# A change to a kernel

A Trainium2 kernel in Tile. Each change is traced through the code before it is run; then its result is given, and at the end why.

## The inputs

From the reference program:

~~~python
kernel_name = 'mk_macaron_d2_jaxref_r4_8c5c6d'
~~~

The reference program's inputs, by name, type and shape:

~~~text
L0_attn_x: float32 [8, 512, 256]
L0_attn_wq: float32 [256, 256]
L0_attn_wk: float32 [256, 256]
L0_attn_wv: float32 [256, 256]
L0_attn_in_proj_w: float32 [768, 256]
L0_attn_in_proj_b: float32 [768]
L0_attn_out_w: float32 [256, 256]
L0_attn_out_b: float32 [256]
L0_ffn_Wg: float32 [256, 8]
L0_ffn_W1: float32 [8, 256, 1024]
L0_ffn_b1: float32 [8, 1024]
L0_ffn_W2: float32 [8, 1024, 256]
L0_ffn_b2: float32 [8, 256]
L1_attn_w_q: float32 [16, 256, 64]
L1_attn_w_k: float32 [16, 256, 64]
L1_attn_w_v: float32 [16, 256, 64]
L1_attn_w_o: float32 [1024, 256]
L1_ffn_gate_w: float32 [16, 256]
L1_ffn_w1: float32 [16, 256, 128]
L1_ffn_w2: float32 [16, 128, 256]
L1_ffn_w3: float32 [16, 256, 128]
L1_ffn_ws1: float32 [256, 256]
L1_ffn_ws2: float32 [256, 256]
L1_ffn_ws3: float32 [256, 256]
~~~

## The kernel

This version passes the check below. Parts that the changes do not touch are left out, as marked.

~~~python
from contextlib import ExitStack
import numpy as np
import concourse.bass as bass
import concourse.tile as tile
from concourse import mybir
from concourse.masks import make_identity
F32 = mybir.dt.float32
BF16 = mybir.dt.bfloat16
I32 = mybir.dt.int32
AF = mybir.ActivationFunctionType
ALU = mybir.AluOpType
AX = mybir.AxisListType
# ... lines 13 to 16 left out
B, S, D = 8, 512, 256
NT = B * S
TT = NT // P
DC = D // P
QT = S // P
# ... lines 22 to 28 left out
NEG = -1.0e30
# ... lines 30 to 33 left out
CH = 512
def bc(ap, axis, n):
    shape = list(ap.shape)
    shape.insert(axis, n)
    return ap.unsqueeze(axis).to_broadcast(shape)
def slot_tiles(t):
    return (t * P * TOPK + E1 * (P - 1)) // P
class Kernel:
    def __init__(self, ctx, tc, w):
# ... lines 43 to 48 left out
        self.x = resid.tile([P, TT, D], F32, name="x")
        x_in = w["x"].rearrange("(t p) d -> p t d", p=P)
        for g in range(TT // QT):
# ... lines 52 to 70 left out
        self.bands = const.tile([P, 2, TT // 2], F32, name="bands")
        nc.vector.tensor_copy(self.bands, iota_i[:, 0:TT].rearrange("p (j c) -> p c j", c=2))
# ... lines 73 to 110 left out
    def clear(self, zero, part, parts):
        for t in PARTS:
            rows = self.slots_d[t].rearrange("(j p) d -> p j d", p=P)
            a, b = slot_tiles(t) * part // parts, slot_tiles(t) * (part + 1) // parts
            self.nc.sync.dma_start(out=rows[:, a:b, :], in_=bc(zero, 1, b - a))
    def ln_tiles(self, pool):
        return pool.tile([P, TT, 2], F32, name="mv"), pool.tile([P, TT], F32, name="rstd")
    def ln_stats(self, pool):
        stats = self.ln_tiles(pool)
        for t in range(0, TT, 8):
            self.ln_range(pool, stats, t, 8)
        return stats
    def ln_range(self, pool, stats, t0, n):
        for t in range(t0, t0 + n):
            self.ln_mean(pool, stats, t)
        self.ln_rest(pool, stats, t0, n, self.ln_root(pool, stats, t0, n))
# ... lines 127 to 130 left out
    def ln_root(self, pool, stats, t0, n):
        y = pool.tile([P, n], F32, name=f"y{n}", bufs=2)
        self.nc.vector.tensor_scalar(y, stats[0][:, t0 : t0 + n, 1], EPS, None, ALU.add)
        self.nc.scalar.activation(y, y, AF.Sqrt)
        return y
    def ln_guess(self, pool, stats, t0, n):
# ... lines 137 to 140 left out
        nc.vector.tensor_scalar(v, stats[0][:, t0 : t0 + n, 1], EPS, None, ALU.add)
# ... lines 142 to 145 left out
        for i in range(3):
# ... lines 147 to 149 left out
            new = stats[1][:, t0 : t0 + n] if i == 2 else small("y", bufs=2)
            nc.vector.scalar_tensor_tensor(new, u, 1.5, y, ALU.add, ALU.mult)
            y = new
    def ln_rest(self, pool, stats, t0, n, y):
        nc = self.nc
        mv, rstd = stats
        ts = slice(t0, t0 + n)
        nc.vector.reciprocal(y, y)
# ... lines 158 to 162 left out
    def ln_apply(self, stats, g, xn, xnT, psum, tag, bufs):
        nc = self.nc
        mv, rstd = stats
        for i in range(QT):
            t = g * QT + i
            nc.vector.tensor_scalar(
                xn[:, i, :], self.x[:, t, :], mv[:, t, 0:1], rstd[:, t : t + 1],
                ALU.subtract, ALU.mult,
            )
        for c in range(DC):
            tp = psum.tile([P, CH], F32, name="tp", tag=tag, bufs=bufs)
            for i in range(QT):
                nc.tensor.transpose(tp[:, i * P : i * P + P], xn[:, i, c * P : c * P + P], self.ident)
            self.evict(xnT[:, c, :], tp, c)
    def evict(self, out, in_, n):
        if n % 2:
            self.nc.scalar.copy(out, in_)
        else:
            self.nc.vector.tensor_copy(out, in_)
    def ffn0(self, n, front):
        with ExitStack() as ctx:
            E = mybir.EngineType
            with self.tc.manual_schedule(engines={E.PE, E.DVE, E.Activation, E.Pool}):
                self._ffn0(ctx, n, front)
    def _ffn0(self, ctx, n, front):
        nc, tc, w = self.nc, self.tc, self.w
        pool = ctx.enter_context(tc.tile_pool(name=f"f0_{n}", bufs=1))
        work = ctx.enter_context(tc.tile_pool(name=f"f0w_{n}", bufs=2))
        psum = ctx.enter_context(tc.tile_pool(name=f"f0p_{n}", bufs=2, space=PSUM))
        WD = D + E0
        xn_d, acc_d = front.xn_d, front.acc_d
        acc_rows = acc_d.rearrange("(t p) d -> p t d", p=P)
        J = TT // 2
        b1 = pool.tile([P, E0, FC], F32, name="b1")
        nc.sync.dma_start(out=b1, in_=w["b1"].rearrange("p (e c) -> p e c", e=E0))
        def weights(e):
            w1 = work.tile([P, DC, FF], F32, name="w1")
            nc.sync.dma_start(out=w1, in_=w["W1"][e].rearrange("(c p) f -> p c f", p=P))
            w2 = work.tile([P, FC, D], F32, name="w2")
# ... lines 202 to 217 stand in the diff
                if g % 2 == 0:
                    front.moments(g + 1, min(2, TT // QT - 1 - g))
                front.columns(g, 0, bank)
                front.columns(g, 1, bank)
                if g + 1 < TT // QT:
                    front.rows(g + 1)
                front.thin(g, bank)
# ... lines 225 to 236 stand in the diff
        b2 = pool.tile([P, E0, D], F32, name="b2")
        nc.sync.dma_start(
            out=b2.rearrange("p e d -> p (e d)"),
            in_=w["b2"].rearrange("e d -> (e d)").unsqueeze(0).to_broadcast([P, E0 * D]),
        )
        M = 15
        sp = psum.tile([P, 2, P], F32, name="sp", tag="tp")
        for c in range(2):
            nc.tensor.transpose(sp[:, c, :], s[:, c].rearrange("p e j -> p (e j)"), self.ident)
        bits = sp.rearrange("p c k -> p (c k)").bitcast(I32)
        high_i = pool.tile([P, D], I32, name="high_i")
        nc.vector.tensor_scalar(high_i, bits, M, None, ALU.arith_shift_right)
        high = pool.tile([P, D], F32, name="high")
        nc.vector.tensor_copy(high, high_i)
        low_i = pool.tile([P, D], I32, name="low_i")
        low = pool.tile([P, D], F32, name="low")
        junk = pool.tile([P, D], F32, name="junk")
        other = pool.tile([P, D], F32, name="other")
        def total(out, weights, r):
            nc.tensor.matmul(out, lhsT=weights, rhs=r, start=True, stop=True)
        def search(vals, between):
            at, found = self.marks[:, 0, :], None
            for b in range(ROUNDS):
                size = float((DIGITS + 1) ** (ROUNDS - 1 - b))
                r = work.tile([P, COUNTED], BF16, name="r", bufs=2)
                ra = work.tile([P, DIGITS - COUNTED], BF16, name="ra", bufs=2)
                for j in range(COUNTED, DIGITS):
                    nc.scalar.activation(
                        other, vals, AF.Sign, bias=at[:, j : j + 1], scale=-1.0,
                        accum_out=ra[:, j - COUNTED : j - COUNTED + 1],
# ... lines 267 to 275 left out
                if b == 0:
                    between()
# ... lines 278 to 335 left out
        shape = [P, 2, E0, J]
        pos_i = pool.tile(shape, I32, name="pos_i")
        nc.vector.tensor_scalar(pos_i, pp, -1.0, None, ALU.add)
        part_i = pool.tile(shape, I32, name="part_i")
        nc.vector.tensor_scalar(part_i, pos_i, 7, None, ALU.arith_shift_right)
        hi = pool.tile(shape, F32, name="hi")
        nc.vector.tensor_copy(hi, part_i)
        part_j = pool.tile(shape, I32, name="part_j")
        nc.vector.tensor_scalar(part_j, pos_i, P - 1, None, ALU.bitwise_and)
        lo = pool.tile(shape, BF16, name="lo")
# ... lines 346 to 350 left out
        for i in range(2):
            t = pool.tile([P, 2, J, SW], BF16, name=f"two{i}")
            nc.gpsimd.memset(t, 0.0)
            twos.append(t)
        def indices(e):
# ... lines 356 to 365 left out
            for k in range(4):
# ... lines 367 to 371 left out
                los.append(lot)
# ... lines 373 to 408 left out
                tp = psum.tile([P, CH], F32, name="tp", tag="tp")
# ... lines 410 to 472 left out
    def attn0(self, front):
        E = mybir.EngineType
        with ExitStack() as ctx, self.tc.manual_schedule(engines={E.PE, E.DVE, E.Activation, E.Pool}):
            self._attn0(ctx, front)
    def _attn0(self, ctx, front):
        nc, tc, w = self.nc, self.tc, self.w
        pool = ctx.enter_context(tc.tile_pool(name="a0", bufs=1))
        work = ctx.enter_context(tc.tile_pool(name="a0w", bufs=2))
        psum = ctx.enter_context(tc.tile_pool(name="a0p", bufs=1, space=PSUM))
        NC = H0 // 4
        N = B * NC
        PAIRS = N // 2
        STEPS = 5
# ... lines 486 to 509 left out
        maskT = work.tile([P, CH], F32, name="raw")[:, :P]
# ... lines 511 to 520 left out
        for i in range(4):
            t = pool.tile([P, QT, 4, 32], F32, name=f"top{i}")
            nc.gpsimd.memset(t, 0.0)
            tops.append(t)
        wide = []
        for i in range(6):
# ... lines 527 to 530 left out
            wide.append((q, k))
        values = []
        for i in range(2):
            t = pool.tile([P, QT, H0, 32], F32, name=f"value{i}")
            nc.gpsimd.memset(t, 1.0)
            values.append(t)
        stats = self.ln_tiles(pool)
        seq, chunk = {}, {}
        def bank(shape, name):
            return psum.tile(shape, F32, name=name, tag="m", bufs=2)
        def normal(b):
            mv, rstd = stats
            st = seq[b] = {}
            xn = st["xn"] = work.tile([P, QT, D], F32, name="xn", bufs=1)
            st["xnT"] = work.tile([P, DC, CH], F32, name="xnT", bufs=1)
            for i in range(QT):
                t = b * QT + i
                nc.vector.tensor_scalar(
                    xn[:, i, :], self.x[:, t, :], mv[:, t, 0:1], rstd[:, t : t + 1],
                    ALU.subtract, ALU.mult,
                )
            rows = self.x[:, b * QT : b * QT + QT, :]
            nc.gpsimd.tensor_tensor(rows, rows, bc(bo, 1, QT), ALU.add)
        def turned(b, c):
            st = seq[b]
            tp = bank([P, CH], "tp")
            for i in range(QT):
                nc.tensor.transpose(tp[:, i * P : i * P + P], st["xn"][:, i, c * P : c * P + P], self.ident)
            nc.scalar.copy(st["xnT"][:, c, :], tp)
        def rope(b, n, c):
            st = seq[b]
            pp = bank([P, CH], "pp")
            for k in range(DC):
                nc.tensor.matmul(
                    pp, lhsT=first[n][:, k, c * P : c * P + P], rhs=st["xnT"][:, k, :],
                    start=(k == 0), stop=(k == DC - 1),
                )
            raw = work.tile([P, CH], F32, name="raw")
            nc.scalar.copy(raw, pp)
            xc = work.tile([P, CH], F32, name=f"xc{c}", bufs=1)
            nc.gpsimd.tensor_tensor(xc, raw, cos, ALU.mult)
            xs = work.tile([P, CH], F32, name=f"xs{c}", bufs=1)
            nc.gpsimd.tensor_tensor(xs, raw, sin, ALU.mult)
# ... lines 574 to 579 left out
        def value(b, half):
# ... lines 581 to 589 left out
            nc.scalar.copy(
                values[b % 2][:, 2 * half : 2 * half + 2, :, :HD0], pp.rearrange("p i (h d) -> p i h d", h=H0)
            )
        def sides(b, m, a):
# ... lines 594 to 601 left out
            nc.scalar.activation(
                t, pq, AF.Identity, bias=bqk[:, a, m : m + 1], scale=(1.0 / HD0**0.5, 1.0)[a]
# ... lines 604 to 612 left out
        def side(b, half):
# ... lines 614 to 619 left out
            nc.scalar.copy(oT, tp)
# ... lines 621 to 630 left out
        def top(p, i):
            a, b = 2 * p, 2 * p + 1
            segments = ([(a, 3)], [(a, 2), (a, 0)], [(a, 1), (b, 1)], [(b, 3)], [(b, 2), (b, 0)])[i]
            sps = [psum.tile([P, 2, CH], F32, name="sp", tag="s", bufs=3) for _ in range(2)]
            at, places = 0, []
            for n, qt in segments:
# ... lines 637 to 644 left out
                places.append((n, qt, at, wd))
                at += wd
            for h in range(4):
                for n, qt, at, wd in places:
                    junk = work.tile([P, CH], BF16, name="junk", bufs=1)
                    nc.vector.tensor_tensor_reduce(
                        out=junk[:, :wd], in0=sps[h // 2][:, h % 2, at : at + wd], in1=mask[:, S - wd :],
                        scale=1.0, scalar=NEG, op0=ALU.add, op1=ALU.max,
# ... lines 653 to 662 left out
        def exps(p, i):
            a, b = 2 * p, 2 * p + 1
            segments = ([(a, 0)], [(a, 1), (a, 3)], [(a, 2), (b, 2)], [(b, 0)], [(b, 1), (b, 3)])[i]
            sts = [psum.tile([P, 2, CH], F32, name="st", tag="s", bufs=3) for _ in range(2)]
# ... lines 667 to 687 left out
            for u in range(2):
                nc.scalar.activation(ex[:, 2 * u : 2 * u + 2, :at], sts[u][:, :, :at], AF.Exp)
        def products(n):
            b, c = divmod(n, NC)
            z = bank([P, CH], "z")
            for kt in range(QT):
                for h in range(4):
                    nc.tensor.matmul(
                        z[32 * h : 32 * h + 32, kt * P :], lhsT=values[b % 2][:, kt, 4 * c + h, :],
                        rhs=chunk[n]["ex", kt][:, h, :], start=(kt == 0), stop=(kt == QT - 1),
                    )
            zs = chunk[n]["zs"] = work.tile([P, CH], F32, name="zs", bufs=1)
            nc.scalar.copy(zs, z)
        def divide(n):
            b, c = divmod(n, NC)
            if c == 0:
                seq[b]["o"] = work.tile([P, QT, D], F32, name="o")
            tp = bank([P, CH], "tpz")
            for qt in range(QT):
                nc.tensor.transpose(
                    tp[:, qt * P : qt * P + P], chunk[n]["zs"][:, qt * P : qt * P + P], self.ident
                )
            tz = work.tile([P, QT, 4, 32], F32, name="tz", bufs=1)
            nc.scalar.copy(tz.rearrange("p q h d -> p (q h d)"), tp)
            rec = work.tile([P, QT, 4], F32, name="rec", bufs=3)
            nc.vector.reciprocal(rec, tz[:, :, :, HD0])
            nc.gpsimd.tensor_tensor(
                seq[b]["o"][:, :, 4 * c * HD0 : 4 * (c + 1) * HD0].rearrange("p q (h d) -> p q h d", h=4),
                tz[:, :, :, :HD0], bc(rec, 3, HD0), ALU.mult,
            )
        def strip():
            return bank([P, CH], "strip")
# ... lines 720 to 726 stand in the diff
        nc.vector.tensor_copy(bvw, bc(bv, 2, P))
        bp = bank([P, D], "bp")
        for c in range(DC):
            nc.tensor.matmul(bp, lhsT=bvw[:, c, :], rhs=wo[:, c, :], start=(c == 0), stop=(c == DC - 1))
        nc.vector.tensor_tensor(bo, bo, bp, ALU.add)
        normal(0)
        for c in range(DC):
            turned(0, c)
        for n in (1, 0):
            for c in range(DC):
                rope(0, n, c)
        self.ln_range(pool, stats, 8, 8)
        for c in range(DC):
            rope(0, 2, c)
        normal(1)
        for c in range(DC):
            turned(1, c)
        for a in (1, 0):
            sides(0, 0, a)
        self.ln_range(pool, stats, 16, 8)
        self.ln_range(pool, stats, 24, 8)
        begin = [
            lambda: sides(0, 1, 1), lambda: sides(0, 1, 0), lambda: value(0, 0), lambda: rope(1, 0, 0),
            lambda: rope(1, 0, 1),
        ]
        for i in range(STEPS):
            top(0, i)
            begin[i]()
            if i == 3:
                lower(0)
        for p in range(PAIRS):
            b, odd = divmod(p, 2)
            a, c = 2 * p, 2 * p + 1
            later = b + 1 < B
            slots = [[[], []] for _ in range(STEPS)]
            def put(i, s, what, *args, when=True):
                if when:
                    slots[i][s].append(lambda: what(*args))
            put(0, 1, lower, c)
            put(1, 0, products, a - 1, when=p > 0)
            put(2, 0, divide, a - 1, when=p > 0)
            put(3, 1, products, a)
            put(4, 0, lower, a + 2, when=p + 1 < PAIRS)
            put(4, 1, divide, a)
            if not odd:
                put(0, 0, rope, b + 1, 1, 0, when=later)
                put(0, 1, rope, b + 1, 1, 1, when=later)
                put(1, 1, value, b, 1)
                put(2, 0, rope, b + 1, 2, 0, when=later)
                put(2, 1, sides, b + 1, 0, 0, when=later)
                put(3, 0, sides, b + 1, 0, 1, when=later)
                put(4, 0, rope, b + 1, 2, 1, when=later)
                put(4, 1, side, b - 1, 0, when=b > 0)
            else:
                put(0, 0, out, b - 1, 0, when=b > 0)
                put(0, 1, side, b - 1, 1, when=b > 0)
                put(0, 1, sides, b + 1, 1, 0, when=later)
                put(1, 1, out, b - 1, 1, when=b > 0)
                put(2, 0, sides, b + 1, 1, 1, when=later)
                put(1, 1, normal, b + 2, when=b + 2 < B)
                put(2, 1, turned, b + 2, 0, when=b + 2 < B)
                put(2, 1, turned, b + 2, 1, when=b + 2 < B)
                put(3, 0, value, b + 1, 0, when=later)
                put(4, 0, rope, b + 2, 0, 0, when=b + 2 < B)
                put(4, 1, rope, b + 2, 0, 1, when=b + 2 < B)
            if odd and b > 0:
                put(2, 0, front.means, b - 1, 0)
                put(3, 0, front.means, b - 1, 2)
# ... lines 795 to 819 stand in the diff
        got = []
        for i, name in enumerate(("w_v", "w_q", "w_k", "w_o")):
            v = t[:, i, :].rearrange("p (c o) -> p c o", c=DC if i < 3 else H1 * DK1 // P)
            nc.sync.dma_start(out=v, in_=w[name].rearrange("(c p) o -> p c o", p=P))
            got.append(v)
        return got
    def attn1(self, weights, one, after):
        with ExitStack() as ctx:
            E = mybir.EngineType
            with self.tc.manual_schedule(engines={E.PE, E.DVE, E.Activation, E.Pool}):
                self._attn1(ctx, weights, one, after)
    def _attn1(self, ctx, weights, one, after):
        nc, tc, w = self.nc, self.tc, self.w
        pool = ctx.enter_context(tc.tile_pool(name="a1", bufs=1, reuse_waits="tile"))
        work = ctx.enter_context(tc.tile_pool(name="a1w", bufs=2, reuse_waits="tile"))
        psum = ctx.enter_context(tc.tile_pool(name="a1p", bufs=1, space=PSUM, reuse_waits="tile"))
        HK = H1 * DK1
        NC = HK // P
        N = B * NC
        wv, wq, wk, wo = weights
        xn, xnT, v, z, chunk = {}, {}, {}, {b: [] for b in range(B)}, {}
        def rows(b, i0, n):
            mv, rstd = self.stats1
            if i0 == 0:
                xn[b] = work.tile([P, QT, D], F32, name="xn", bufs=1)
            for i in range(i0, i0 + n):
                t = b * QT + i
                nc.vector.tensor_scalar(
                    xn[b][:, i, :], self.x[:, t, :], mv[:, t, 0:1], rstd[:, t : t + 1], ALU.subtract, ALU.mult
                )
            if i0 + n == QT:
                ts = slice(b * QT, b * QT + QT)
                nc.gpsimd.tensor_tensor(self.x[:, ts, :], self.x[:, ts, :], xn[b], ALU.add)
        def bank(name):
            return psum.tile([P, CH], F32, name=name, tag="m", bufs=3)
        def columns(b, c):
            if c == 0:
                xnT[b] = work.tile([P, DC, CH], F32, name="xnT")
            tp = bank("tpn")
            for i in range(QT):
                nc.tensor.transpose(tp[:, i * P : i * P + P], xn[b][:, i, c * P : c * P + P], self.ident)
            self.evict(xnT[b][:, c, :], tp, c)
        def value(b, h, i):
# ... lines 863 to 865 left out
            for k in range(DC):
                nc.tensor.matmul(
                    pp, lhsT=xnT[b][:, k, i * P : i * P + P], rhs=wv[:, k, h * CH : h * CH + CH],
# ... lines 869 to 871 left out
        def side(n, a):
# ... lines 873 to 875 left out
            for k in range(DC):
                nc.tensor.matmul(
                    pp, lhsT=(wq, wk)[a][:, k, c * P : c * P + P], rhs=xnT[b][:, k, :],
# ... lines 879 to 885 left out
        def scores(n, half):
# ... lines 887 to 891 left out
            for i in range(2):
                qt = 2 * half + i
                sp = psum.tile([P, 2, CH], F32, name="sp", tag="s", bufs=2)
                sps.append(sp)
# ... lines 896 to 900 left out
            for i, sp in enumerate(sps):
# ... lines 902 to 905 left out
                for j in range(2):
                    nc.scalar.activation(
                        ex[:, j, :], sp[:, j, :], AF.Exp,
# ... lines 909 to 914 left out
            tp = psum.tile([P, QT, P], F32, name="tp", tag="m", bufs=3)
# ... lines 916 to 918 left out
        def reciprocals(n):
            ch = chunk[n]
            rec = work.tile([P, QT, 2], F32, name="rec", bufs=2)
            nc.vector.reciprocal(rec, ch["sums"])
            ch["wide"] = work.tile([P, QT, 2, DK1], F32, name="wide", bufs=1)
            nc.scalar.copy(ch["wide"], bc(rec, 3, DK1))
        def spread(n):
# ... lines 926 to 932 left out
            nc.scalar.copy(ch["rs"], rp)
# ... lines 934 to 944 left out
        def scale(n):
            zn = work.tile([P, CH], F32, name="zn", bufs=11)
            nc.vector.tensor_tensor(zn, chunk[n]["zp"], chunk[n]["rs"], ALU.mult)
            z[n // NC].append(zn)
# ... lines 949 to 958 left out
        front = Front(self, after, ctx)
# ... lines 960 to 962 left out
        def pieces(n):
            for _ in range(n):
                if todo:
                    todo.pop(0)()
# ... lines 967 to 969 left out
        def roots(ranges):
            ys = []
            def first():
                for stats, t0, n in ranges:
                    ys.append(self.ln_root(pool, stats, t0, n))
            def second():
                for (stats, t0, n), y in zip(ranges, ys):
                    self.ln_rest(pool, stats, t0, n, y)
            return [first, second]
        def each(f, *args):
            return lambda: f(*args)
        def gathered(t):
            def late():
                one.add(1, t - 2, range(2, TOPK))
            got = []
            if 0 <= t - 2:
                got = [each(one.add, 1, t - 2, range(0, 2)), late]
            if t < one.parts[1]:
                got.append(each(one.gather, 1, t, 2))
            return got
        a = after.parts[0]
        groups = a // QT
        steps = after.routing(0, front.lg, front.pool, row_psum)
# ... lines 993 to 996 left out
        def listed(n):
            b, c = divmod(n, NC)
            got = gathered(n - 1) if 1 <= n <= one.parts[1] + 2 else []
            if c == 0:
                ranges = []
                if b == 0:
                    ranges.append((self.stats1, QT, 2 * QT))
                elif 2 <= b < B - 1:
                    got += [each(means, self.stats1, (b + 1) * QT + i) for i in range(0, QT, 2)]
                    ranges.append((self.stats1, (b + 1) * QT, QT))
                if 2 <= b <= groups:
                    got += [each(means, after.stats, (b - 2) * QT + i) for i in range(0, QT, 2)]
                    ranges.append((after.stats, (b - 2) * QT, QT))
                if ranges:
                    got += roots(ranges)
                if b < B - 1:
                    got += [each(rows, b + 1, i, 2) for i in range(0, QT, 2)]
            if (b, c) == (groups, 4):
                got += [each(means, after.stats, (b - 1) * QT + i) for i in range(0, QT, 2)]
                got += roots([(after.stats, (b - 1) * QT, QT)])
            return got
        def fill(n, half):
            b, c = divmod(n, NC)
            if half == 0:
# ... lines 1021 to 1023 left out
                if c == 3 and 2 <= b <= groups or (b, c) == (groups, 6):
                    got += turned.pop(0)
# ... lines 1026 to 1031 left out
            elif b > 0 and c < QT:
                got.append(each(project, b - 1, c))
            if b < B - 1:
                if c == 3:
                    got += [each(columns, b + 1, k) for k in range(DC)]
# ... lines 1037 to 1039 left out
        rows(0, 0, QT)
        for k in range(DC):
            columns(0, k)
        side(0, 0)
        side(0, 1)
        for g in range(2 * N + 1):
# ... lines 1046 to 1050 left out
            if half == 1 and n > 0:
                scale(n - 1)
# ... lines 1053 to 1065 left out
            if n < N:
                scores(n, half)
                if half == 1 and (c == 2 and 2 <= b <= groups or (b, c) == (groups, 5)):
                    turned.append(front.units(b - 2 if c == 2 else b - 1, row_psum))
                if n >= NC * groups + 7 and not flags["routed"]:
                    todo += [routing] * max(0, 4 - len(todo))
                pieces(2 - half)
                if flags["routed"] and sends:
                    front.send(sends.pop(0))
# ... lines 1075 to 1078 left out
        scale(N - 1)
        while todo:
            pieces(1)
        while sends:
            front.send(sends.pop(0))
        for i in range(QT):
            project(B - 1, i)
    def topk(self, pool, vals, n, k, hots):
        nc = self.nc
        T = vals.shape[1]
        left = pool.tile([P, T, n], F32, name=f"left{n}")
        nc.vector.tensor_copy(left, vals)
        for r in range(k):
            m = pool.tile([P, T], F32, name="m", bufs=2)
            nc.vector.tensor_reduce(m, left, AX.X, ALU.max)
            yield
            rank = pool.tile([P, T, n], F32, name=f"rank{n}")
            nc.vector.tensor_tensor(rank, left, bc(m, 2, n), ALU.is_equal)
            nc.vector.tensor_tensor(rank, rank, bc(self.desc[:, 0:n], 1, T), ALU.mult)
            yield
            m = pool.tile([P, T], F32, name="m", bufs=2)
            nc.vector.tensor_reduce(m, rank, AX.X, ALU.max)
            nc.vector.tensor_tensor(hots[:, r], rank, bc(m, 2, n), ALU.is_equal)
            yield
            if r < k - 1:
                nc.vector.scalar_tensor_tensor(left, hots[:, r], -2.0, left, ALU.mult, ALU.add)
class Gate:
    def __init__(self, k, n, ctx):
        self.k, nc = k, k.nc
        self.pool = pool = ctx.enter_context(k.tc.tile_pool(name=f"g0_{n}", bufs=1, reuse_waits="tile"))
        self.xn_d = k.dram.tile([NT, D + E0], F32, name=f"xn_d{n}")
        self.acc_d = k.dram.tile([NT, D], F32, name=f"acc_d{n}")
        self.xn_rows = self.xn_d.rearrange("(t p) d -> p t d", p=P)
        self.acc_rows = self.acc_d.rearrange("(t p) d -> p t d", p=P)
        self.wg = pool.tile([P, DC, E0], F32, name="wg")
# ... lines 1114 to 1120 stand in the diff
    def roots(self, g, n, table=True):
        k, at = self.k, (self.pool, self.stats, g * QT, n * QT)
        if table:
            k.ln_rest(*at, k.ln_root(*at))
        else:
            k.ln_guess(*at)
    def moments(self, g, n):
        if n > 0:
            for u in range(g, g + n):
                self.means(u, 0)
                self.means(u, 2)
            self.roots(g, n)
    def keep(self, groups):
        for g in groups:
            if g not in self.kept:
                self.kept.add(g)
                ts = slice(g * QT, g * QT + QT)
                self.k.nc.sync.dma_start(out=self.acc_rows[:, ts, :], in_=self.k.x[:, ts, :])
    def rows(self, g, pooled=(1, 3)):
        nc, (mv, rstd) = self.k.nc, self.stats
        xn = self.xn[g] = self.place([P, QT, D], "xn")
        for i in range(QT):
            t = g * QT + i
            (nc.gpsimd if i in pooled else nc.vector).tensor_scalar(
                xn[:, i, :], self.k.x[:, t, :], mv[:, t, 0:1], rstd[:, t : t + 1], ALU.subtract, ALU.mult
            )
        nc.sync.dma_start(out=self.xn_rows[:, g * QT : g * QT + QT, 0:D], in_=xn)
    def columns(self, g, c, bank):
        nc = self.k.nc
        if c == 0:
            self.xnT[g] = self.place([P, DC, CH], "xnT")
        tp = bank()
        for i in range(QT):
            nc.tensor.transpose(tp[:, i * P : i * P + P], self.xn[g][:, i, c * P : c * P + P], self.k.ident)
        nc.scalar.copy(self.xnT[g][:, c, :], tp)
    def thin(self, g, bank):
        nc = self.k.nc
        lp = bank()[:E0, :]
        for c in range(DC):
            nc.tensor.matmul(
                lp, lhsT=self.wg[:, c, :], rhs=self.xnT[g][:, c, :], start=(c == 0), stop=(c == DC - 1)
            )
        self.line[g] = self.place([P, CH], "line")[:E0, :]
        nc.scalar.copy(self.line[g], lp)
    def tall(self, g, bank):
        nc = self.k.nc
        tp = bank()[:, : QT * E0]
        for i in range(QT):
# ... lines 1169 to 1210 stand in the diff
        self.base = (0, parts[0])
        self.tiles = [slot_tiles(t) for t in parts]
        self.slots_d = [k.slots_d[t] for t in parts]
        self.ys_d = [k.ys_d[t] for t in parts]
        late, most = k.late, max(parts)
        self.slot = [late.tile([P, TOPK, most], I32, name=f"slot{h}", bufs=2) for h in range(2)]
        self.coef = [late.tile([P, TOPK, most], F32, name=f"coef{h}", bufs=2) for h in range(2)]
        self.owner = [late.tile([1, slot_tiles(most)], I32, name=f"owner{h}") for h in range(2)]
        self.stats = k.ln_tiles(late)
        self.sent, self.of_part = [], ([], [])
        self.got, self.y = [], {}
    def rows(self, engine, out, t):
        mv, rstd = self.stats
        engine.tensor_scalar(
            out, self.k.x[:, t, :], mv[:, t, 0:1], rstd[:, t : t + 1], ALU.subtract, ALU.mult
        )
    def send(self, h, t, row):
        nc, tc = self.k.nc, self.k.tc
        key = f"slots{self.n}{h}"
        for r in range(TOPK):
            inst = nc.gpsimd.indirect_dma_start(
                out=self.slots_d[h][:, :],
                out_offset=bass.IndirectOffsetOnAxis(ap=self.slot[h][:, r, t : t + 1], axis=0),
                in_=row, in_offset=None,
                bounds_check=self.tiles[h] * P - 1, oob_is_err=True,
            ).ins
            before = self.sent[-2:-1]
            for other in before:
                tc.add_manual_dep(inst, other.name, SYNC, reason="two transfers at a time")
            tc.declare_no_dep(inst, group=key, keep=before, reason="slots of one part are all different")
            tc.add_to_no_dep_group(key, inst)
            self.sent.append(inst)
            self.of_part[h].append(inst)
    def routing(self, h, lg, pool, row_psum):
# ... lines 1245 to 1251 left out
        nc.scalar.activation(score, score, AF.Exp)
        m = pool.tile([P, HT], F32, name="m", bufs=2)
        nc.vector.tensor_reduce(m, score, AX.X, ALU.add)
        nc.vector.reciprocal(m, m)
# ... lines 1256 to 1322 left out
    def gather(self, h, t, flying):
        nc, tc = self.k.nc, self.k.tc
        y = self.y[h, t] = self.k.late.tile([P, TOPK, D], F32, name="yg", bufs=2)
        for r in range(TOPK):
# ... lines 1327 to 1333 left out
            self.got.append(inst)
    def add(self, h, t, ranks=range(TOPK)):
        at = self.base[h] + t
        x = self.k.x[:, at, :]
        for r in ranks:
            self.k.nc.vector.scalar_tensor_tensor(
                x, self.y[h, t][:, r, :], self.coef[h][:, r, t : t + 1], x, ALU.mult, ALU.add
            )
    def collect(self, h, flying, then=None):
        def step(t):
            def run():
                if t >= 2:
                    self.add(h, t - 2)
                    if then is not None:
                        then(self.base[h] + t - 2)
                if t < self.parts[h]:
                    self.gather(h, t, flying)
            return run
        return [step(t) for t in range(self.parts[h] + 2)]
    def enter(self, ctx):
# ... lines 1354 to 1356 left out
        self.work = ctx.enter_context(tc.tile_pool(name=f"f1w_{n}", bufs=2, reuse_waits="tile"))
        self.route = ctx.enter_context(tc.tile_pool(name=f"f1r_{n}", bufs=1, reuse_waits="tile"))
        self.psum = ctx.enter_context(tc.tile_pool(name=f"f1p_{n}", bufs=1, space=PSUM, reuse_waits="tile"))
        self.xn = k.wide.tile([P, TT, D], F32, name="wide")
        self.xnT, self.acts = {}, {}
# ... lines 1362 to 1385 left out
    def normal(self, g):
        for t in range(g * QT, g * QT + QT):
            self.rows(self.k.nc.vector, self.xn[:, t, :], t)
    def columns(self, g):
        nc = self.k.nc
        self.xnT[g] = self.pool.tile([P, DC, CH], F32, name="xnT", bufs=5)
        for c in range(DC):
            tp = self.psum.tile([P, CH], F32, name="tp", tag="x", bufs=2)
            for i in range(QT):
                nc.tensor.transpose(
                    tp[:, i * P : i * P + P], self.xn[:, g * QT + i, c * P : c * P + P], self.k.ident
                )
            nc.scalar.copy(self.xnT[g][:, c, :], tp)
    def logits(self, g, lg, at):
        for i in range(QT):
            for c in range(DC):
                self.k.nc.tensor.matmul(
                    lg[:, at + i, :], lhsT=self.xnT[g][:, c, i * P : i * P + P], rhs=self.gw[:, c, :],
# ... lines 1404 to 1408 left out
    def shared(self, g):
        nc, x = self.k.nc, self.k.x
        SC = SHARED // P
        def hidden(s):
            hs = []
            def pe():
                for wt in (self.ws1, self.ws3):
                    hp = self.psum.tile([P, CH], F32, name="hp", tag="h", bufs=2)
                    for c in range(DC):
                        nc.tensor.matmul(
                            hp, lhsT=wt[:, c, s * P : s * P + P], rhs=self.xnT[g][:, c, :],
                            start=(c == 0), stop=(c == DC - 1),
                        )
                    hs.append(hp)
                sg = self.work.tile([P, CH], F32, name="sg")
                nc.scalar.activation(sg, hs[0], AF.Silu)
                hs.append(sg)
# ... lines 1426 to 1429 left out
        def outputs(i):
            box = []
            t = g * QT + i
            def pe():
                yp = self.psum.tile([P, D], F32, name="yp", tag="y", bufs=2)
                box.append(yp)
# ... lines 1436 to 1444 left out
    def tile_steps(self):
        k, nc, tc = self.k, self.k.nc, self.k.tc
        psum, work = self.psum, self.work
        where = [(h, i, min(2, self.tiles[h] - i)) for h in range(2) for i in range(0, self.tiles[h], 2)]
        st = [{} for _ in where]
        def load(j):
# ... lines 1451 to 1458 left out
            for other in self.of_part[h]:
                tc.add_manual_dep(inst, other.name, SYNC, reason="all rows of the part are there")
# ... lines 1461 to 1512 left out
        first = sum(h == 0 for h, _, _ in where)
        return load, step, len(where) + 4, first
def advance(steps, n):
    for _ in range(n):
# ... lines 1517 to 1519 left out
class Pump:
    def __init__(self):
        self.units, self.pending = [], None
    def feed(self, more):
        self.units += more
    def run(self, n):
        for _ in range(n):
            if self.units:
                pe, dve = self.units.pop(0)
                pe()
            else:
                dve = None
            if self.pending is not None:
                self.pending()
            self.pending = dve
def ffn1_before(k, f):
    E = mybir.EngineType
    nc = k.nc
    with ExitStack() as ctx, k.tc.manual_schedule(engines={E.PE, E.DVE, E.Activation, E.Pool, E.SP}):
# ... lines 1539 to 1546 left out
        f.columns(0)
        k.ln_range(f.route, f.stats, 8, a - 8)
        f.columns(1)
        f.logits(0, lg, 0)
        f.normal(2)
        f.columns(2)
# ... lines 1553 to 1555 left out
        groups = [f.shared(g) for g in range(TT // QT)]
        pump.feed(groups[0][0] + groups[1][0] + groups[0][1] + groups[2][0])
        steps = f.routing(0, lg, f.route, f.row_psum)
        pump.run(1)
        more = True
        while more:
            more = advance(steps, 3)
            pump.run(1)
        for t in range(a):
            f.send(0, t, f.xn[:, t, :])
# ... lines 1566 to 1570 left out
        pump.feed(groups[1][1] + groups[2][1])
        pump.run(2)
        f.normal(3)
        f.normal(4)
        pump.run(2)
        f.columns(3)
        k.ln_range(f.route, f.stats, a + 8, TT - a - 8)
        pump.run(2)
        f.columns(4)
        f.logits(3, lg, 0)
        for g in range(5, 8):
            f.normal(g)
            pump.run(2)
        pump.run(len(pump.units))
        f.logits(4, lg, QT)
        pump.feed(groups[3][0])
        for g in range(5, 8):
            f.columns(g)
            pump.run(1)
            f.logits(g, lg, (g - 3) * QT)
        pump.feed(groups[4][0] + groups[3][1])
        for g in range(5, 8):
            pump.feed(groups[g][0] + groups[g - 1][1])
        pump.feed(groups[7][1])
        steps = f.routing(1, lg, f.route, f.row_psum)
        more = True
        while more:
            more = advance(steps, 2)
            pump.run(1)
        for t in range(f.parts[1]):
            f.send(1, t, f.xn[:, a + t, :])
        while pump.units or pump.pending:
            pump.run(1)
        def ready(t):
# ... lines 1605 to 1607 left out
        coming = f.collect(0, 2, ready)
        begin, weights = first + 5, None
        for i in range(total):
            step(i)
            if i == begin:
                weights = k.attn1_weights()
            if i >= begin and (i - begin) % 3 == 0 and coming:
                coming.pop(0)()
# ... lines 1616 to 1618 left out
class Front:
    def __init__(self, k, f, ctx):
        self.k, self.f = k, f
        self.pool = ctx.enter_context(k.tc.tile_pool(name="front", bufs=1, reuse_waits="tile"))
# ... lines 1623 to 1625 left out
        self.xn = {}
    def normal(self, t0):
        xn = self.pool.tile([P, QT, D], F32, name="xn")
        for i in range(QT):
            self.f.rows(self.k.nc.gpsimd, xn[:, i, :], t0 + i)
        return xn
    def units(self, g, row_psum):
        k, nc = self.k, self.k.nc
        xn = self.normal(g * QT)
        xnT = self.pool.tile([P, DC, CH], F32, name="xnT")
        def column(c):
            def run():
                tp = row_psum(CH)
                for i in range(QT):
                    nc.tensor.transpose(tp[:, i * P : i * P + P], xn[:, i, c * P : c * P + P], k.ident)
                k.evict(xnT[:, c, :], tp, c)
            return run
        def logits():
            lg = row_psum(QT * E1).rearrange("p (t e) -> p t e", e=E1)
            for i in range(QT):
                for c in range(DC):
                    nc.tensor.matmul(
                        lg[:, i, :], lhsT=xnT[:, c, i * P : i * P + P], rhs=self.gw[:, c, :],
                        start=(c == 0), stop=(c == DC - 1),
                    )
            nc.vector.tensor_copy(self.lg[:, g * QT : g * QT + QT, :], lg)
        return [column(c) for c in range(DC)] + [logits]
    def send(self, t):
        if t % QT == 0:
            self.out = self.pool.tile([P, QT, D], F32, name="xn")
        row = self.out[:, t % QT, :]
        self.f.rows(self.k.nc.gpsimd, row, t)
        self.f.send(0, t, row)
def ffn1_after(k, f, out):
# ... lines 1660 to 1662 left out
    with ExitStack() as ctx, k.tc.manual_schedule(engines={E.PE, E.DVE, E.Activation, E.Pool, E.SP}):
# ... lines 1664 to 1671 left out
        k.ln_range(f.route, f.stats, a, TT - a)
        for g in range(a // QT, TT // QT):
            f.normal(g)
            f.columns(g)
# ... lines 1676 to 1678 left out
        left = {t: 2 for t in range(TT)}
# ... lines 1680 to 1684 left out
        begin = first + 5
        rest = list(range(a // QT))
        for i in range(total):
            step(i)
            if not sending:
                sending = not advance(steps, 4)
                if sending:
                    for t in range(f.parts[1]):
                        f.send(1, t, f.xn[:, a + t, :])
            elif rest and i % 2 == 0:
                f.normal(rest.pop(0))
            if i >= begin and (i - begin) % 3 != 2 and early:
                early.pop(0)()
        last = f.collect(1, 4, done)
        pump = Pump()
        order = list(range(a // QT, TT // QT)) + list(range(a // QT))
        def hidden(g):
            def turned():
                if g not in f.xnT:
                    f.columns(g)
            hs, os_ = f.shared(g)
            (pe, dve), rest = hs[0], hs[1:]
            return [((lambda: (turned(), pe())), dve)] + rest, [
                (pe, (lambda dve=dve, t=g * QT + i: (dve(), done(t)))) for i, (pe, dve) in enumerate(os_)
            ]
        groups = [hidden(g) for g in order]
        pump.feed(groups[0][0])
        for one, two in zip(groups, groups[1:]):
            pump.feed(two[0] + one[1])
        pump.feed(groups[-1][1])
        at = 0
        while pump.units or pump.pending:
            pump.run(1)
            at += 1
            if at % 2 == 0 and early:
                early.pop(0)()
            elif at % 2 == 0 and last:
                last.pop(0)()
        for late in last:
            late()
def tile_kernel(tc, w, out):
    with ExitStack() as ctx:
# ... lines 1727 to 1729 left out
        with ExitStack() as inner:
            front = Gate(k, 1, inner)
            k.attn0(front)
            k.ffn0(1, front)
        k.late = ctx.enter_context(tc.tile_pool(name="late", bufs=1))
        k.wide = ctx.enter_context(tc.tile_pool(name="wide", bufs=1))
        small, large = PARTS
        k.stats1 = k.late.tile([P, TT, 2], F32, name="mv1"), k.late.tile([P, TT], F32, name="rstd1")
        one = Grouped(k, 0, (small, large))
        weights = ffn1_before(k, one)
        two = Grouped(k, 1, (large, small))
        k.attn1(weights, one, two)
# ... lines 1742 to 1784 left out
def program(arrays, body):
    import concourse.bacc as bacc
    nc = bacc.Bacc("TRN2", target_bir_lowering=False, num_devices=1)
    w = {
        name: nc.dram_tensor(f"in_{name}", a.shape, mybir.dt.from_np(a.dtype), kind="ExternalInput").ap()
# ... lines 1790 to 1795 left out
def kernel(**inputs):
# ... lines 1797 to 1800 left out
    return r.results[0]["out_0"].reshape(B, S, D)
~~~

## The check

Each version is built for the chip and then run in the instruction-level simulator with its race detector on. The run must end, and the outputs must be finite and agree with the reference within bounds. A version can fail by a data race, a semaphore race, a deadlock, NaN or inf, wrong values, a read of memory that it has not written, or a refusal by the build. The simulator fills memory that was never written with NaN and refuses most reads of bytes that still belong to an earlier tile. Tile gives a tile its slot at its first write; tiles of one tag take their slots in the order in which the code first writes them, while other ready work may be reordered; a deadlock over slots is found when the kernel is built.

## Change 1, to the kernel above

~~~diff
--- before.py
+++ after.py
@@ -202,16 +202,10 @@
             nc.sync.dma_start(out=w2, in_=w["W2"][e].rearrange("(c p) h -> p c h", p=P))
             return w1, w2
         s = pool.tile([P, 2, E0, J], F32, name="s")
-        def sigmoid(t0, t1):
-            r = front.raw[:, t0:t1, :]
-            nc.scalar.activation(r, r, AF.Exp, scale=-1.0)
-            nc.vector.tensor_scalar(r, r, 1.0, None, ALU.add)
-            nc.vector.reciprocal(r, r)
-            nc.vector.tensor_copy(s[:, :, :, t0 // 2 : t1 // 2], r.rearrange("p (j c) e -> p c e j", c=2))
         def bank():
             return psum.tile([P, CH], F32, name="tp", tag="tp")
-        front.place = lambda shape, name: work.tile(shape, F32, name=name, bufs=3 if name == "xn" else 2)
         if n == 0:
+            front.place = lambda shape, name: work.tile(shape, F32, name=name, bufs=3 if name == "xn" else 2)
             front.moments(0, 1)
             front.rows(0)
             for g in range(TT // QT):
@@ -225,12 +219,10 @@
                 if g > 0:
                     front.tall(g - 1, bank)
                 if g == 6:
-                    sigmoid(0, 24)
+                    front.sigmoid(0, 24)
             front.tall(7, bank)
-            sigmoid(24, TT)
-        else:
-            front.finish(bank, lambda: sigmoid(0, 24))
-            sigmoid(24, TT)
+            front.sigmoid(24, TT)
+        nc.vector.tensor_copy(s, front.raw.rearrange("p (j c) e -> p c e j", c=2))
         wts = weights(0)
         nc.sync.dma_start(out=front.xn_rows[:, :, D:], in_=front.raw)
         front.keep(range(TT // QT))
@@ -720,7 +712,11 @@
         def place(shape, name):
             return work.tile(shape, F32, name={"line": "raw"}.get(name, name), bufs=2 if name == "line" else 1)
         front.place = place
-        units = front.units(range(5))
+        units = front.units()
+        def unit(n=1):
+            for _ in range(n):
+                if len(units) > 4:
+                    units.pop(0)(strip)
         self.ln_range(pool, stats, 0, 8)
         nc.vector.tensor_scalar(bqk[:, 0, :], bqk[:, 0, :], 1.0 / HD0**0.5, None, ALU.mult)
         bvw = work.tile([P, CH], F32, name="xs0", bufs=1)[:, : DC * P].rearrange("p (c o) -> p c o", c=DC)
@@ -795,25 +791,36 @@
                 put(2, 1, front.keep, [b - 1])
             if p == PAIRS - 4:
                 put(3, 1, front.roots, 0, 5, False)
+            if p == PAIRS - 2:
+                put(1, 1, front.roots, 5, 1, False)
+            if p == PAIRS - 1:
+                put(3, 0, front.roots, 6, 1, False)
             if p >= PAIRS - 3:
                 for i in range(0 if p > PAIRS - 3 else 2, STEPS):
                     for u in range(2):
-                        slots[i][u].append(lambda: units.pop(0)(strip) if units else None)
+                        put(i, u, unit)
             for i in range(STEPS):
                 if p + 1 < PAIRS:
                     top(p + 1, i)
-                for unit in slots[i][0]:
-                    unit()
+                for run in slots[i][0]:
+                    run()
                 exps(p, i)
-                for unit in slots[i][1]:
-                    unit()
+                for run in slots[i][1]:
+                    run()
         products(N - 1)
+        unit()
         divide(N - 1)
+        unit(2)
         for half in range(2):
             side(B - 1, half)
         for half in range(2):
             out(B - 1, half)
             front.means(B - 1, 2 * half)
+        unit(len(units))
+        front.roots(B - 1, 1, False)
+        front.rows(B - 1, pooled=(3,))
+        for one in units:
+            one(strip)
     def attn1_weights(self):
         nc, w = self.nc, self.w
         t = self.wide.tile([P, 4, DC * H1 * DK1], F32, name="wide")
@@ -1114,7 +1121,7 @@
         nc.sync.dma_start(out=self.wg, in_=k.w["Wg"].rearrange("(c p) e -> p c e", p=P))
         self.raw = pool.tile([P, TT, E0], F32, name="raw")
         self.stats = k.ln_tiles(pool)
-        self.xn, self.xnT, self.line, self.kept, self.ready = {}, {}, {}, set(), set()
+        self.xn, self.xnT, self.line, self.kept = {}, {}, {}, set()
     def means(self, g, i):
         for t in range(g * QT + i, g * QT + i + 2):
             self.k.ln_mean(self.pool, self.stats, t)
@@ -1169,42 +1176,31 @@
             nc.tensor.transpose(
                 tp[:, i * E0 : i * E0 + E0], self.line[g][:, i * P : i * P + P], self.k.ident[:E0, :E0]
             )
-        nc.vector.tensor_scalar(
-            self.raw[:, g * QT : g * QT + QT, :].rearrange("p t e -> p (t e)"), tp, -87.0, None, ALU.max
-        )
-    def units(self, groups):
+        nc.scalar.copy(self.raw[:, g * QT : g * QT + QT, :].rearrange("p t e -> p (t e)"), tp)
+    def sigmoid(self, t0, t1):
+        nc, r = self.k.nc, self.raw[:, t0:t1, :]
+        nc.vector.tensor_scalar(r, r, -87.0, None, ALU.max)
+        nc.scalar.activation(r, r, AF.Exp, scale=-1.0)
+        nc.vector.tensor_scalar(r, r, 1.0, None, ALU.add)
+        nc.vector.reciprocal(r, r)
+    def units(self):
         def one(g):
             def first(bank):
                 self.columns(g, 0, bank)
             def second(bank):
                 self.columns(g, 1, bank)
-                if g + 1 in groups:
+                if g + 1 < TT // QT - 1:
                     self.rows(g + 1)
             def third(bank):
                 self.thin(g, bank)
             def fourth(bank):
                 self.tall(g, bank)
-                self.ready.add(g)
+                if g >= TT // QT - 2:
+                    self.sigmoid(0 if g < TT // QT - 1 else g * QT, g * QT + QT)
             return [first, second, third, fourth]
         def begin(bank):
-            self.rows(groups[0])
-        return [begin] + [u for g in groups for u in one(g)]
-    def finish(self, bank, between):
-        rest = [g for g in range(TT // QT) if g not in self.ready]
-        self.roots(rest[0], len(rest) - 1, False)
-        self.rows(rest[0])
-        self.rows(rest[1])
-        self.roots(rest[-1], 1, False)
-        self.rows(rest[-1], pooled=(3,))
-        for g in rest:
-            self.columns(g, 0, bank)
-            self.columns(g, 1, bank)
-            self.thin(g, bank)
-            if g - 1 in rest:
-                self.tall(g - 1, bank)
-                if g - 1 == 5:
-                    between()
-        self.tall(rest[-1], bank)
+            self.rows(0)
+        return [begin] + [u for g in range(TT // QT) for u in one(g)]
 class Grouped:
     def __init__(self, k, n, parts):
         self.k, self.n, self.parts = k, n, parts
~~~

### Trace

1. The hunks in the diff's order.
 - `_ffn0`, first part: the local `sigmoid` goes. `front.place = ...` moves under `if n == 0`.
 - `_ffn0`, second part: the calls become `front.sigmoid`, the `else` with `finish` goes, and one `tensor_copy` fills all of `s` from `front.raw`.
 - `_attn0`, head: `units()` takes no groups, and a helper `unit(n)` pops while more than four units remain.
 - `_attn0`, slots: new `roots` at p = 14 and p = 15, unit slots now go through `put`, and the loop variable becomes `run`. The tail gains calls of `unit`, `roots`, `rows` and the last units. Tags touched in attention's own pools: PSUM "m" (2 slots); SBUF "xn", "xnT" (1 slot each) and "raw" (2 slots).
 - `Gate`: `ready` goes, `tall` evicts with `nc.scalar.copy`, `sigmoid` becomes a method, `units` covers all groups, and `finish` goes.

2. Loop numbers. `b, odd = divmod(p, 2)` and `a, c = 2 * p, 2 * p + 1` give four chunks per sequence, so N = 32 and PAIRS = 16. TT = 4096/128 = 32 and QT = 4, so there are eight groups. The list has 1 + 8·4 = 33 units: index 0 is `begin`, and group g has 1+4g to 4+4g.

3. Are the pops counted right? At p = 13 the range starts at 2: three steps by two sides, six units (0–5). At p = 14 there are ten (6–15), at p = 15 ten (16–25). After `products(N - 1)` one more (26), and after `divide(N - 1)` two more (27, 28). That is 29 popped and four left, exactly group 7 (29–32). `unit(len(units))` then loops four times, each with `len(units) > 4` false. The closing `for one in units: one(strip)` runs the four after `front.rows(B - 1, ...)`. No unit is lost or run twice.

4. Does the name `unit` survive? `put` stores `lambda: what(*args)`, with `what` bound per call. The inner loops now use `run`, so the helper is not overwritten. `slots` is rebuilt per p together with `put`. This closes.

5. Does each `rows(g)` find its `rstd`? `second` of group g calls `rows(g + 1)` for g + 1 < 7.
 - Groups 0–4: `front.roots, 0, 5` sits at p = 12, slot (3,1). `begin` runs at p = 13, and `rows(4)` is index 14 at p = 14, step 4. Their means end at p = 11, where b - 1 = 4.
 - Group 5: means at p = 13, slots (2,0) and (3,0); roots at p = 14, slot (1,1); `rows(5)` is index 18, p = 15, slot (1,0). In order.
 - Group 6: means at p = 15, slots (2,0) and (3,0). Roots are also put in (3,0), later in the text, so they run after `means(6, 2)`. `rows(6)` is index 22: steps 0, 1 and 2 take 16–21, so 22 is slot (3,0). The unit puts follow the roots put in the text, so its entry comes third there. Tight, yet ordered.
 - Group 7: both `front.means(B - 1, 2 * half)` come in the tail, then `front.roots(B - 1, 1, False)`, then `rows`.

6. Is x final when read? `out(6, 1)` is put at p = 15, slot (1,1), ahead of `means(6, 0)` in (2,0). `out(7, half)` precedes `means(7, 2 * half)` within each trip of the tail. The `+ bo` write in `normal(7)` falls at p = 11. No later write to x is printed in `_attn0`.

7. Slots of "xn" and "xnT", one each. `rows(g + 1)` is emitted after `columns(g, 1)` within `second`, so PE's last reads of `xn[g]` are already queued; the other reader is the outgoing DMA, already issued. `columns(g + 1, 0)` claims "xnT" after `thin(g)`, its only reader. For group 7, `rows(7)` comes after index 26 and the "xnT" claim after index 27. No claim waits on a read emitted later.

8. Could the claim of "xnT" at p = 13 hit sequence 7's tile, since `value(7, 0)` is at p = 13 (3,0) and `value(7, 1)` at p = 14 (1,1)? The operand lines of `value` are left out. The place is unchanged: the old list also ran index 1 at p = 13, step 2. Printed order adds something independent: `turned(b + 2, ...)` in (2,1) already replaces the one "xnT" ahead of `value(b + 1, 0)` in (3,0) at each earlier odd pair. The change introduces no new overlap here.

9. "raw" and "m". A line is written in `third` and read in `fourth`, the next unit. Ropes stop at p = 12 since b + 2 < 8 fails from b = 6 and `later`, b + 1 < 8, fails at b = 7, so only lines claim "raw" afterwards. Each `strip()` bank is filled and copied inside one unit; the new unit between `products` and `divide` finds z already followed by `nc.scalar.copy(zs, z)`. Two slots suffice, with Tile's waits between PE writes and ACT reads.

10. Operand legality. `tall` now reads PSUM by ScalarE in fp32 into SBUF; the Trainium skill's PSUM page allows ScalarE reads. `sigmoid` then works on SBUF only, on VectorE and ScalarE. No GpSimd operand in PSUM is added; `pooled=(3,)` reads x, mv and rstd in SBUF.

11. Values of `sigmoid`. The clamp at -87 still precedes Exp, so exp(87), about 6e37, stays finite. Coverage for n = 1: the fourth of group 6 calls (0, 28) after `tall` for 0–6, and group 7 calls (28, 32). Disjoint and complete. For n = 0: at g = 6 `tall(5)` is done, so tiles 0–23 are ready for (0, 24); after `tall(7)`, (24, 32). No tile receives the function twice, and none is rewritten by a later `tall`.

12. Is `s` fully written? Shape [P, 2, E0, 16]; `raw` [P, 32, E0] rearranged with c = 2 gives [P, 2, E0, 16]. Three free dims, as the old copy had. It follows both branches, and `xn_rows[:, :, D:]` is sent from the same final `raw`, as before.

13. Lost or stale names. `self.ready` and `finish` appear in no other printed line. With n = 1, the shown part of `_ffn0` no longer calls `rows` or `columns`, so the old `place` over attention's closed pool is not used there. With n = 0 it is set before `moments(0, 1)` and `rows(0)`. Lines 410 to 472 are left out.

14. Rows of `xn_d`: groups 0–7 each get one `dma_start` in `rows`, all in attention for n = 1. `front.keep(range(TT // QT))` still covers whatever is missing, after x is final.

15. Space. Guess sizes were 20, 8 and 4 columns; now 20, 4, 4 and 4. No new tag in attention; `_ffn0` with n = 1 loses three. The scratch of `ln_guess` is partly left out, but its n = 4 form was already called, for group 7.

16. Weighing. The riskiest new access is `rows(6)` at p = 15, slot (3,0), which reads `rstd` made in that very slot; it closes with `put(3, 0, front.roots, 6, 1, False)` standing ahead of the unit puts. Second is the count of 29 pops, which agrees with the guard of four. No fault was found on the printed lines; the remaining doubt lies in left-out helpers. The forecast is that this version will pass.

Verdict before the run: it passes the check (chance of passing: 90 in 100).

### Result

The version passed the check. It also gave the right result on a Trainium2 chip.

## Why change 1 passed

A near version read memory that it had not written, or went out of bounds:

~~~text
RuntimeError: Attempt to read data for sbuf tensor rstd_3220 (id: 364) accessed memory that's potentially conflicting with
  - rstd_133 (line 117, 
~~~

From that version to this one:

~~~diff
--- before.py
+++ after.py
@@ -795,5 +795,5 @@
                 put(1, 1, front.roots, 5, 1, False)
             if p == PAIRS - 1:
-                put(4, 0, front.roots, 6, 1, False)
+                put(3, 0, front.roots, 6, 1, False)
             if p >= PAIRS - 3:
                 for i in range(0 if p > PAIRS - 3 else 2, STEPS):
~~~

The order was tightest at group 6. `begin` is unit 0 and group g holds units 1+4g to 4+4g, so `rows(6)`, called in group 5's `second`, is unit 22. Six units run at p = 13 and ten at p = 14, so p = 15 begins with unit 16 and reaches unit 22 in slot (3,0).

`rows` reads `rstd[:, t : t + 1]`. For tiles 24 to 27 these columns are written by `ln_guess`, through `stats[1][:, t0 : t0 + n] if i == 2`. Here `put(3, 0, front.roots, 6, 1, False)` stands after `put(3, 0, front.means, b - 1, 2)` and before the loop that puts the units, so slot (3,0) runs means, roots, rows.

The near version put the roots in (4,0), after that read. Tile orders conflicting accesses as traced and cannot move a later write ahead of the read. The columns therefore still held an earlier tile's bytes, and the message names `rstd_3220` against `rstd_133`. The message is cut off; that the read is `rows(6)` is likely, since only this line differs.

The rule comes from the code's order and the check's refusal of bytes that belong to an earlier tile.

The trace in hindsight. The forecast was right. Step 5 decided it: it placed unit 22 in slot (3,0) of p = 15 and found the roots put earlier in the same slot, the very place where the near version broke. Step 3's count (6, 10, 10, then 1 and 2, four left) recounts correctly. 

Step 8 rested on the left-out operand lines of `value`, and step 13 on left-out lines of `_ffn0`; step 15 could not see the scratch in `ln_guess`. The pass settles these doubts for the simulator and the build; the chip run, which gave the right result, is separate evidence.

To carry over. When work is moved into numbered slots drained from a queue, count which queue entry lands in each slot, and check that the entry reading a statistic comes after the one writing its columns, including the order of puts within one slot.
